# A change to a kernel

A Trainium2 kernel in raw Bass. Each change is traced through the code before it is run; then its result is given, and at the end why.

## The inputs

From the reference program:

~~~python
kernel_name = 'mk_cond_resid_d4_seqx_r4_9261a8'
~~~

The reference program's inputs, by name, type and shape:

~~~text
x: float32 [8, 256, 256]
cond_1024: float32 [8, 256]
L0_cond_W_z: float32 [256, 256]
L0_cond_U_z: float32 [256, 256]
L0_cond_C_z: float32 [256, 256]
L0_cond_b_z: float32 [256]
L0_cond_W_r: float32 [256, 256]
L0_cond_U_r: float32 [256, 256]
L0_cond_C_r: float32 [256, 256]
L0_cond_b_r: float32 [256]
L0_cond_W: float32 [256, 256]
L0_cond_U: float32 [256, 256]
L0_cond_C: float32 [256, 256]
L0_cond_b: float32 [256]
L1_cond_W_f: float32 [256, 256]
L1_cond_b_f: float32 [256]
L1_cond_W_i: float32 [256, 256]
L1_cond_b_i: float32 [256]
L1_cond_W_h: float32 [256, 256]
L1_cond_b_h: float32 [256]
L2_cond_Wk: float32 [256, 768]
L2_cond_Wr: float32 [256, 768]
L3_cond_gate_w: float32 [768, 4]
L3_cond_gate_b: float32 [4]
L3_cond_time_w: float32 [256, 8]
L3_cond_time_b: float32 [8]
L3_cond_ew1: float32 [4, 256, 1024]
L3_cond_eb1: float32 [4, 1024]
L3_cond_ew2: float32 [4, 1024, 256]
L3_cond_eb2: float32 [4, 256]
L3_cond_sw1: float32 [256, 1024]
L3_cond_sb1: float32 [1024]
L3_cond_sw2: float32 [1024, 256]
L3_cond_sb2: float32 [256]
~~~

## The kernel

This version passes the check below. Parts that the changes do not touch are left out, as marked.

~~~python
from contextlib import ExitStack
import concourse.bass as bass
from concourse import mybir
F32 = mybir.dt.float32
F16 = mybir.dt.float16
ACT = mybir.ActivationFunctionType
ALU = mybir.AluOpType
AX_X = mybir.AxisListType.X
P = 128
B, T, D = 8, 256, 256
K = D // P
TOK = B * T
SPLIT_SCALE = 64.0
UNSCALE = 1.0 / SPLIT_SCALE
EPS = 1e-8
E = 4
HID = 1024
FC = HID // P
TS = 16
TC = TS * B
N_TILES = T // TS
LAST_UP = TS - 2
MAX_BLOCKS = -(-(E + 1) * FC // (LAST_UP + 1))
CH = 8
CC = CH * B
PAIR = 2 * CH
LAST_UP = TS - 2
NT = 512
N_LOADS = TOK // NT
L_HEAD = T // 3
L_PROPRIO = T - 2 * L_HEAD
CUTS = [0, *sorted((L_HEAD % TS, 2 * L_HEAD % TS)), TS]
HEAD, WRIST = range(0, L_HEAD // TS), range(-(-L_HEAD // TS), 2 * L_HEAD // TS)
def networks(tile):
    masked = [1 + 2] if tile in HEAD else [1 + 1] if tile in WRIST else []
    return [m for m in range(E + 1) if m not in masked]
PIECE = 256
UNIT = 3 * PIECE
N_STAGE = 2
W1_PIECES = 3 * K * D // PIECE
BY_POOL = (1, 3, 6, 8, 11, 13)
ROUTED = 4
IN_LATE = 16 * 8
DOUBLED = K * D
SPLIT = 2 * 3 * K * D + 2 * (E + 1) * K * HID
N_PIECES = W1_PIECES + SPLIT // PIECE
N_UNITS = -(-N_PIECES // 3)
def build(nc, xT, condT, w0, u0, c0, b0, b1, split, gate_w, time_w, small_b, eb1, eb2,
          ident, bsel, lower, mask_tok, out):
    with ExitStack() as ctx:
        def sb(name, shape, dt=F32):
            return ctx.enter_context(nc.sbuf_tensor(name, shape, dt))
        def sem(name):
            return ctx.enter_context(nc.semaphore(name))
        X = sb("X", [P, K, TOK])
        pre = sb("pre", [P, 3 * K * TOK])
        bufG, bufI = (pre[:, i * K * TOK:(i + 1) * K * TOK].rearrange("p (j t) -> p j t", t=T) for i in range(2))
        temps = [2 * K * TOK]
        def temp(n):
            temps[0] += n
            return pre[:, temps[0] - n:temps[0]]
        f_c, i_c, c_c, sum_c, norm_f, norm_i = (temp(K * CC).rearrange("p (k n) -> p k n", k=K) for _ in range(6))
        decay_m, decay_a, decay = (temp(K * B * (CH + 1)).rearrange("p (j t) -> p j t", t=CH + 1) for _ in range(3))
        I = temp(P)
        x1_parts = temp(K * CC).bitcast(F16).rearrange("p (h k n) -> p h k n", h=2, k=K)
        rows_y = pre[:, :].rearrange("p (t c) -> p t c", c=3 * K * B)
        rows_last = sb("rows_last", [P, T, K * B])
        x_parts = sb("x_parts", [P, 2, 2, K, CC], F16)
# ... lines 69 to 71 left out
        U0h, U0l, W1h, W1l, W0h, W0l = (early[:, i, :].rearrange("p (g k n) -> p g k n", g=3, k=K) for i in range(6))
        late = early[:, :, :].rearrange("p i n -> p (i n)").bitcast(F32)
        G = late[:, 0:2 * MAX_BLOCKS * TC].rearrange("p (c j n) -> p c j n", c=2, n=TC)
# ... lines 75 to 80 left out
        WR, WK = (0, 1, 2), (5 + 2 * (E + 1) * K * HID // DOUBLED, 3, 4)
# ... lines 82 to 104 left out
        zeros, eps, mark = sb("zeros", [P, T]), sb("eps", [P, 1]), sb("mark", [P, 8])
# ... lines 106 to 121 left out
        bank = [ctx.enter_context(nc.psum_tensor(f"bank{i}", [P, 512], F32)) for i in range(8)]
        in_w0, in_u0, in_small, in_late = sem("in_w0"), sem("in_u0"), sem("in_small"), sem("in_late")
        in_eb2 = sem("in_eb2")
        in_x = [sem(f"in_x{i}") for i in range(N_LOADS)]
# ... lines 126 to 134 left out
        rh_hi_ready, rh_32_ready, rh_lo_ready = sem("rh_hi_ready"), sem("rh_32_ready"), sem("rh_lo_ready")
        h_hi_ready, h_32_ready, h_lo_ready = sem("h_hi_ready"), sem("h_32_ready"), sem("h_lo_ready")
        zh_ready, x1_added = sem("zh_ready"), sem("x1_added")
        last_info, suffix_ready, weighted_ready = sem("last_info"), sem("suffix_ready"), sem("weighted_ready")
        x1_ready, last_psum, last_gates, last_norm, last_decay, sgc_ready, hidden_ready = (sem(n) for n in (
            "x1_ready", "last_psum", "last_gates", "last_norm", "last_decay", "sgc_ready", "hidden_ready"))
        x2_double, x2_hi, x2_parts, x3_hi = sem("x2_double"), sem("x2_hi"), sem("x2_parts"), sem("x3_hi")
# ... lines 142 to 165 left out
        def piece_scale(n):
            doubled = isinstance(n, int) and (n in (W1_PIECES, W1_PIECES + 1) or n >= N_PIECES - 2)
            return SPLIT_SCALE * (2 if doubled else 1)
        def chunk_pieces(t0, c):
            if c == 0:
                return list(range(W1_PIECES))
            n = [t0 * 3 // CH + 3 + j if isinstance(t0, int) else t0 * 3 // CH + (3 + j) for j in range(3)]
            return [i for i in n if not isinstance(i, int) or i < N_PIECES]
        HI_STEPS = lambda c: (0, 1, 2, 3, 4, 5) if c == 0 else (0, 1, 5)
        LO_PLACES = lambda c: tuple((u, 0) for u in range(1, 7)) if c == 0 else ((0, 1), (5, 0), (7, 0))
        @block.sync
        def _(sp):
            sp.dma_start(stage_w0, w0).then_inc(in_w0, 16)
            for i in range(N_LOADS):
                cols = slice(i * NT, (i + 1) * NT)
                sp.dma_start(X[:, :, cols], xT[:, :, cols]).then_inc(in_x[i], 16)
                if i == 0:
                    sp.dma_start(stage_c0, c0).then_inc(in_small, 16)
                    for dst, src in ((cond[:, :, :], condT), (b0s[:, :], b0), (I[:, :], ident)):
                        sp.dma_start(dst, src).then_inc(in_small, 16)
                    sp.dma_start(stage_u0, u0).then_inc(in_u0, 16)
            for dst, src in ((b1s[:, :], b1), (eb1s[:, :], eb1), (gws[:, :, :], gate_w),
                             (tws[:, :, :], time_w), (sbb[:, :], small_b), (low[:, :], lower), (bs[:, :], bsel),
                             (mtok[:, :, :], mask_tok)):
                sp.dma_start(dst, src).then_inc(in_late, 16)
            for n in range(N_UNITS):
                if n >= N_STAGE:
                    sp.wait_ge(stage_free, 3 * (n - N_STAGE + 1))
                m = min(UNIT, W1_PIECES * PIECE + SPLIT - n * UNIT)
                sp.dma_start(stage[:, n % N_STAGE, 0:m], split[:, n * UNIT:n * UNIT + m]).then_inc(staged[n % N_STAGE], 16)
            sp.wait_ge(hh_psum, T)
            sp.dma_start(eb2b, eb2).then_inc(in_eb2, 16)
            for r in range(N_TILES):
                if r in BY_POOL:
                    sp.wait_ge(pool_out_ready, BY_POOL.index(r) + 1)
                else:
                    sp.wait_ge(out_ready, r + 1 - sum(i < r for i in BY_POOL))
                sp.dma_start(out[:, r * TS:(r + 1) * TS, :].rearrange("b t d -> t b d"),
                             rows_last[:, r * TS:(r + 1) * TS, :].rearrange("p t c -> p (t c)")).then_inc(out_done, 16)
            sp.wait_ge(out_done, 16 * N_TILES)
        flat3 = lambda t: t.rearrange("p a c -> p (a c)")
        def halves(t):
            return t.rearrange("p (k b) -> p k b", k=K)
        def routed_rows(t0, m):
            if m < E:
                return flat3(rows_y[:, bass.ds(t0, TS), :])[:, (m - 1) * D:m * D]
            return flat3(rows_last[:, bass.ds(t0, TS), :])
# ... lines 213 to 253 left out
        def project(out_, wh, wl, m, parts, start):
            cols = slice(m * P, (m + 1) * P)
            for k in range(K):
                for n, (w, h) in enumerate(((wh, 0), (wl, 0), (wh, 1))):
                    last = nc.tensor.matmul(out_, w[:, k, cols], parts[:, h, k, :].rearrange("p (t b) -> p t b", b=B),
                                            start=start and k == 0 and n == 0, stop=False, skip_group_check=True)
            return last
        chunk_bank = lambda n: bank[n][:, 0:CC * K].rearrange("p (t m b) -> p t m b", t=CH, m=K)
        RZH = [[chunk_bank(2 * g + c) for g in range(3)] for c in range(2)]
        GF, O = ([bank[n][:, 0:CH * gates * K * 2 * B].rearrange("p (t g h b) -> p t g h b", t=CH, h=2, b=B) for n in banks]
                 for gates, banks in ((2, (2, 3)), (1, (4, 7))))
        P1 = [bank[6 + n][:, 0:CC].rearrange("p (t b) -> p t b", b=B) for n in range(2)]
        L1_ORDER = ((0, 0), (1, 0), (0, 1), (1, 1), (2, 0), (2, 1))
        def gate_products(psum, wh, wl, a, gate, part, blocks=range(K)):
            for m in blocks:
                for k in range(K):
                    for w in ((wh, wl) if part == "hi" else (wh,)):
                        last = nc.tensor.matmul(psum[:, m, :], w[:, gate, k, m * P:(m + 1) * P], a[:, k * B:(k + 1) * B],
                                                start=False, stop=False, skip_group_check=True)
            return last
        def blocks_of(s, nets):
            blocks = [(p, m, f) for p, m in enumerate(nets) for f in range(FC)]
            n = LAST_UP + 1
            return blocks[s * len(blocks) // n:(s + 1) * len(blocks) // n] if 0 <= s < n else []
# ... lines 278 to 293 left out
        def _(pe):
# ... lines 295 to 301 left out
            def condition0(c, g):
                for h in range(2):
                    v = v0_parts[:, h:h + 1, g * K * B:(g + 1) * K * B]
                    nc.tensor.matmul(bank[2 * g + c % 2][:, 0:CC * K].rearrange("p (t n) -> p t n", t=CH), I64[:, :],
                                     v.broadcast_to([P, CH, K * B]), start=h == 0, stop=False, skip_group_check=True)
            def project0(c, g, m):
                project(RZH[c % 2][g][:, :, m, :], W0h[:, g], W0l[:, g], m, x_parts[:, c % 2], start=False)
            def project1(n):
                g, m = L1_ORDER[n]
                return project(P1[n % 2], W1h[:, g], W1l[:, g], m, x1_parts, start=True)
            def chunk0(t0, c):
                for u in range(CH):
                    t = t0 + u
                    R, Z, H = (RZH[c % 2][g][:, u] for g in range(3))
                    h16 = hs16[:, :, 1]
                    pe.wait_ge(h_hi_ready, t + 1)
                    gate_products(R, U0h, U0l, h16, 0, "hi")
                    pe.wait_ge(h_lo_ready, t + 1)
                    gate_products(R, U0h, U0l, hl_, 0, "lo").then_inc(r_psum, 1)
                    gate_products(Z, U0h, U0l, h16, 1, "hi")
                    gate_products(Z, U0h, U0l, hl_, 1, "lo").then_inc(z_psum, 1)
                    ahead = c < T // CH - 1
                    if ahead and 1 <= u <= 3 * K:
                        project0(c + 1, (u - 1) // K, (u - 1) % K)
                    pe.wait_ge(rh_hi_ready, t + 1)
                    gate_products(H, U0h, U0l, rhh, 2, "hi")
                    pe.wait_ge(rh_lo_ready, t + 1)
                    gate_products(H, U0h, U0l, rhl, 2, "lo").then_inc(hh_psum, 1)
                    if ahead and u < 2:
                        for g in ((0, 1), (2,))[u]:
                            condition0(c + 1, g)
                    if c >= 1 and 1 <= u <= 3 * K:
                        if c == 1 and u == 1:
                            pe.wait_ge(stage_free, W1_PIECES)
                        project1(u - 1)
# ... lines 337 to 349 left out
            for c in range(T // CH - 2, T // CH):
                chunk0(c * CH, c)
            pe.wait_ge(x1_ready, 1)
            for n in range(3 * K):
                if n >= 1:
                    pe.wait_ge(last_gates, n)
                project1(n).then_inc(last_psum, 1)
            def project2(c, n):
                g, m = divmod(n, K)
                banks, at = (GF, n) if g < 2 else (O, m)
                project(banks[c % 2][:, :, at, 0, :], gate_at(Sh, WK[g]), gate_at(Sl, WK[g]), m, x_parts[:, c % 2],
                        start=at == 0)
            def step2(t, s):
                c, u = divmod(s, CH)
                step_gf, step_o = GF[c % 2][:, u], O[c % 2][:, u]
                def low_weights(psum, gate, blocks):
                    for m in blocks:
                        for k in range(K):
                            nc.tensor.matmul(psum[:, (gate % 2) * K + m, 0, :], gate_at(Sl, WR[gate])[:, k, m * P:(m + 1) * P],
                                             hh_[:, k * B:(k + 1) * B], start=False, stop=False, skip_group_check=True)
                def high_weights(psum, gate):
                    for m in range(K):
                        for k in range(K):
                            last = nc.tensor.matmul(psum[:, (gate % 2) * K + m], gate_at(Sh, WR[gate])[:, k, m * P:(m + 1) * P],
                                                    h_parts[:, :, k * B:(k + 1) * B], start=False, stop=False,
                                                    skip_group_check=True)
                    return last
                pe.wait_ge(s_hi_ready, t + 1)
                low_weights(step_gf, 0, range(K))
                low_weights(step_gf, 1, range(K))
                low_weights(step_o, 2, range(1))
                pe.wait_ge(s_lo_ready, t + 1)
                high_weights(step_gf, 0)
                high_weights(step_gf, 1).then_inc(gf_psum, 1)
                low_weights(step_o, 2, range(1, K))
                high_weights(step_o, 2).then_inc(o_psum, 1)
                if 1 <= u <= 3 * K:
                    if u == 1:
                        pe.wait_ge(x2_parts, t + (2 * CH - u))
                    project2(c + 1, u - 1)
# ... lines 390 to 440 left out
            def tile(t0, nets, parity):
                for s in range(TS):
                    step2(t0 + s, s)
                    step3(t0 + s, s, nets, x3_parts[:, 1 - parity])
# ... lines 445 to 453 left out
        def _(act):
            nc.scalar.preload_act_table(ACT.Sigmoid)
            act.wait_ge(in_w0, 16)
            nc.scalar.activation(flat4(W0h), stage_w0, ACT.Identity, scale=SPLIT_SCALE).then_inc(w0_hi, 1)
            act.wait_ge(in_small, 64)
            nc.scalar.activation(sgc[:, :, :], cond[:, :, :], ACT.Sigmoid).then_inc(sgc_ready, 1)
            act.wait_ge(in_u0, 16)
            nc.scalar.activation(flat4(U0h), stage_u0, ACT.Identity, scale=SPLIT_SCALE).then_inc(u0_hi, 1)
            def gate1(n):
                g, m = L1_ORDER[n]
                dst = (f_c, i_c, c_c)[g][:, m, :].rearrange("p (t b) -> p t b", b=B)
                return nc.scalar.activation(dst, P1[n % 2], ACT.Sigmoid if g < 2 else ACT.Identity,
                                            bias=b1s[:, g * K + m:g * K + m + 1], scale=UNSCALE)
            def guarded(dst):
                src = norm_f[:, :, :].rearrange("p k (t b) -> p k b t", b=B)
                return nc.scalar.activation(dst.rearrange("p (k b) t -> p k b t", k=K), src, ACT.Identity, bias=eps[:, 0:1])
            def split_high(n, t0, c, j):
                unit = j // 3 if c == 0 else (c + 1) % N_STAGE
                if j % 3 == 0:
                    act.wait_ge(staged[unit], 16 if c == 0 else t0 + 16 + CH * (c % 2))
                nc.scalar.activation(piece(n)[0], stage[:, unit, j % 3 * PIECE:(j % 3 + 1) * PIECE], ACT.Identity,
                                     scale=piece_scale(n)).then_inc(split_hi, CH)
            def chunk0(t0, c):
                for u in range(CH):
                    t = t0 + u
                    R, Z, H = (RZH[c % 2][g][:, u].rearrange("p m b -> p (m b)") for g in range(3))
                    act.wait_ge(r_psum, t + 1)
                    nc.scalar.activation(gr[:, :], R, ACT.Sigmoid, scale=UNSCALE).then_inc(r_sig, 1)
                    act.wait_ge(z_psum, t + 1)
                    nc.scalar.activation(fma_m[:, :, 1], Z, ACT.Sigmoid, scale=UNSCALE).then_inc(z_sig, 1)
                    act.wait_ge(hh_psum, t + 1)
                    nc.scalar.activation(fma_ab[:, :, 0], H, ACT.Tanh, scale=UNSCALE).then_inc(hh_tanh, 1)
                    if c >= 1 and u >= 2:
                        if c == 1 and u == 2:
                            act.wait_ge(in_late, IN_LATE)
                        ins = gate1(u - 2)
                        if c == T // CH - 1 and u == CH - 1:
                            ins.then_inc(last_gates, 1)
                    if c >= 2 and u == 2:
                        guarded(decay_m[:, :, 1:])
                    if c >= 2 and u == 3:
                        guarded(bufG[:, :, bass.ds(t0 - 2 * CH, CH)])
                    for j, n in enumerate(chunk_pieces(t0, c)):
                        if HI_STEPS(c)[j] == u:
                            split_high(n, t0, c, j)
            for c in range(2):
                chunk0(c * CH, c)
            with act.Fori(PAIR, T - 2 * PAIR + 1, PAIR) as t0:
                for c in range(2):
                    chunk0(t0 + c * CH, 2 + c)
            for c in range(T // CH - 2, T // CH):
                chunk0(c * CH, c)
            act.wait_ge(last_norm, 1)
            guarded(decay_m[:, :, 1:])
            guarded(bufG[:, :, T - 2 * CH:T - CH]).then_inc(last_decay, 1)
            act.wait_ge(last_info, 1)
            for n in range(3 * K):
                act.wait_ge(last_psum, n + 1)
                gate1(n).then_inc(last_gates, 1)
            nc.scalar.preload_act_table(ACT.Gelu_apprx_tanh)
            act.wait_ge(last_norm, 2)
            guarded(decay_m[:, :, 1:])
            guarded(bufG[:, :, T - CH:T]).then_inc(last_decay, 1)
            def step2(t):
                act.wait_ge(gf_ready, t + 1)
                gates = gf_sum[:, :, :].rearrange("p (g m) b -> p g (m b)", g=2)
                nc.scalar.activation(cell_gates, gates, ACT.Tanh, scale=UNSCALE / 4)
                nc.scalar.activation(cell_add[:, :, 3], gates[:, 0], ACT.Tanh, scale=UNSCALE / 4).then_inc(gf_tanh, 1)
                act.wait_ge(o_ready, t + 1)
                nc.scalar.activation(gz[:, :], flat(o_sum[:, :, :]), ACT.Tanh, scale=UNSCALE / 4).then_inc(o_tanh, 1)
                act.wait_ge(c_ready, t + 1)
                nc.scalar.activation(tcell[:, :], cells[:, :, 4], ACT.Tanh).then_inc(c_tanh, 1)
# ... lines 526 to 537 left out
            def tile(t0, nets, _):
                for s in range(TS):
                    step2(t0 + s)
                    step3(t0 + s, s, nets)
# ... lines 542 to 549 left out
        def _(dve):
            steps = [0]
            def then_wait(ins):
                steps[0] += 1
                ins.then_inc(dve_step, 1)
                dve.wait_ge(dve_step, steps[0])
# ... lines 556 to 560 left out
            then_wait(nc.vector.memset(cell_buf[:, :], 0.0))
            for slot, factor in ((1, -1.0), (3, 1.0), (4, 0.5)):
                nc.vector.memset(cell_mul[:, :, slot], factor)
            nc.vector.memset(decay_m[:, :, :], 0.0)
            then_wait(nc.vector.memset(decay_a[:, :, :], 0.0))
            nc.vector.memset(hs32, 0.0).then_inc(h_32_ready, 1)
            nc.vector.memset(hs16[:, :, :], 0.0).then_inc(h_hi_ready, 1)
            nc.vector.memset(hl_, 0.0).then_inc(h_lo_ready, 1)
# ... lines 569 to 572 left out
            def x0_hi(t, c):
                return nc.vector.tensor_copy(x_parts[:, c % 2, 0], X[:, :, bass.ds(t * B, CC)])
            def x0_lo(t, c):
                return nc.vector.tensor_tensor(x_parts[:, c % 2, 1], X[:, :, bass.ds(t * B, CC)], x_parts[:, c % 2, 0],
                                               ALU.subtract)
# ... lines 578 to 595 left out
            def fma(out_):
                return nc.vector.tensor_tensor_scan(out_, flat3(fma_m), flat3(fma_ab), 0.0,
                                                    ALU.mult, ALU.add)
            def x1_hi(t):
                return nc.vector.tensor_tensor(x1_parts[:, 0], X[:, :, bass.ds(t * B, CC)], halves(zeros[:, 0:K * CC]), ALU.add)
            def x1_lo(t):
                return nc.vector.tensor_tensor(x1_parts[:, 1], X[:, :, bass.ds(t * B, CC)], x1_parts[:, 0], ALU.subtract)
            def gate_sum(k):
                return nc.vector.scalar_tensor_tensor(sum_c[:, k, :], f_c[:, k, :], EPS, i_c[:, k, :], ALU.add, ALU.add)
            def gate_inverse(k):
                return nc.vector.reciprocal(sum_c[:, k, :], sum_c[:, k, :])
            def normal_f():
                return nc.vector.tensor_tensor(norm_f, f_c, sum_c, ALU.mult)
            def normal_i():
                return nc.vector.tensor_tensor(norm_i, i_c, sum_c, ALU.mult)
            by_b = lambda ap: ap.rearrange("p k (t b) -> p k b t", b=B)
            def new_info(t):
                return nc.vector.tensor_tensor(bufI[:, :, bass.ds(t, CH)].rearrange("p (k b) t -> p k b t", k=K),
                                               by_b(norm_i), by_b(c_c), ALU.mult)
            def decay_scan():
                return nc.vector.tensor_tensor_scan(flat3(decay), flat3(decay_m), flat3(decay_a), 0.0, ALU.mult, ALU.add)
            def decay_carry():
                return nc.vector.tensor_copy(decay_a[:, :, 0], decay[:, :, CH])
            def add_decay(t):
                x = by_b(X[:, :, bass.ds(t * B, CC)])
                return nc.vector.tensor_tensor(x, x, decay[:, :, 1:].rearrange("p (k b) t -> p k b t", k=K), ALU.add)
            def split_low(n, t0, c, j):
                unit = j // 3 if c == 0 else (c + 1) % N_STAGE
                hi, lo = piece(n)
                dve.wait_ge(split_hi, (n + 1) * CH if isinstance(n, int) else t0 * 3 + CH * (4 + j))
                nc.vector.scalar_tensor_tensor(lo, stage[:, unit, j % 3 * PIECE:(j % 3 + 1) * PIECE], piece_scale(n), hi,
                                               ALU.mult, ALU.subtract).then_inc(stage_free, 1)
            def between(u, place, t0, c):
                x1, gates, tail, ahead = c >= 1, c >= 1, c >= 2, c < T // CH - 2
                if place == 0:
                    if u == 0 and x1:
                        x1_lo(t0 - CH)
                    if u == 1 and tail:
                        normal_f()
                    if u == 2 and tail:
                        new_info(t0 - 2 * CH)
                    if u == 3 and tail:
                        decay_scan()
                    if u == 4 and gates:
                        gate_sum(0)
                    if u == 5 and tail:
                        decay_carry()
                    if u == 6 and gates:
                        gate_sum(1)
                else:
                    if u == 1 and tail:
                        normal_i()
                    if u == 2 and ahead:
                        x0_hi(t0 + 2 * CH, c)
                    if u == 3 and tail:
                        add_decay(t0 - 2 * CH)
                    if u == 5 and ahead:
                        x0_lo(t0 + 2 * CH, c)
                    if u == 4 and gates:
                        gate_inverse(0)
                    if u == 6 and gates:
                        gate_inverse(1)
                    if u == 7:
                        x1_hi(t0)
                for j, n in enumerate(chunk_pieces(t0, c)):
                    if LO_PLACES(c)[j] == (u, place):
                        split_low(n, t0, c, j)
            def chunk0(t0, c):
                for u in range(CH):
                    t = t0 + u
                    h, new = hs32[:, u % 2, :, 1], hs32[:, (u + 1) % 2]
                    dve.wait_ge(r_sig, t + 1)
                    nc.vector.tensor_tensor(rhh[:, :], gr[:, :], h, ALU.mult).then_inc(rh_hi_ready, 1)
                    nc.vector.tensor_tensor(rh32, gr[:, :], h, ALU.mult).then_inc(rh_32_ready, 1)
                    dve.wait_ge(rh_32_ready, t + 1)
                    nc.vector.tensor_tensor(rhl[:, :], rh32, rhh[:, :], ALU.subtract).then_inc(rh_lo_ready, 1)
                    dve.wait_ge(z_sig, t + 1)
                    nc.vector.scalar_tensor_tensor(fma_ab[:, :, 1], fma_m[:, :, 1], 1.0, h, ALU.subtract, ALU.mult,
                                                   reverse0=True).then_inc(zh_ready, 1)
                    between(u, 0, t0, c)
                    dve.wait_ge(hh_tanh, t + 1)
                    dve.wait_ge(zh_ready, t + 1)
                    fma(flat3(hs16[:, :, :])).then_inc(h_hi_ready, 1)
                    fma(flat3(new)).then_inc(h_32_ready, 1)
                    dve.wait_ge(h_32_ready, t + 2)
                    nc.vector.tensor_tensor(hl_, new[:, :, 1], hs16[:, :, 1], ALU.subtract).then_inc(h_lo_ready, 1)
                    xs = X[:, :, bass.ds(t * B, B)]
                    nc.vector.tensor_tensor(xs, xs, halves(new[:, :, 1]), ALU.add).then_inc(x1_added, 1)
                    if u == CH - 1:
                        dve.wait_ge(x1_added, t + 1)
                    between(u, 1, t0, c)
# ... lines 687 to 693 left out
            for c in range(T // CH - 2, T // CH):
                chunk0(c * CH, c)
            def last_tail(n, t):
                then_wait(normal_i())
                if n == 1:
                    dve.wait_ge(last_gates, 1)
                new_info(t).then_inc(last_info, 1)
                dve.wait_ge(last_decay, n)
                then_wait(decay_scan())
                add_decay(t)
                then_wait(decay_carry())
            normal_f().then_inc(last_norm, 1)
            dve.wait_ge(last_norm, 1)
            x1_lo(T - CH).then_inc(x1_ready, 1)
            last_tail(1, T - 2 * CH)
            dve.wait_ge(last_gates, 1 + 4)
            for k in range(K):
                then_wait(gate_sum(k))
            for k in range(K):
                then_wait(gate_inverse(k))
            normal_f().then_inc(last_norm, 1)
            dve.wait_ge(last_gates, 1 + 3 * K)
            last_tail(2, T - CH)
            rows = lambda k: range(k * B, (k + 1) * B)
            for k in range(K):
                for j in rows(k):
                    ins = nc.vector.tensor_tensor_scan(bufG[:, j, ::-1], bufG[:, j, ::-1], zeros[:, :], 1.0,
                                                       ALU.mult, ALU.add)
                if k == 0:
                    ins.then_inc(suffix_ready, 1)
            ins.then_inc(suffix_ready, 1)
            for k in range(K):
                dve.wait_ge(suffix_ready, k + 1)
                half = slice(k * B, (k + 1) * B)
                nc.vector.tensor_tensor(bufI[:, half, :], bufI[:, half, :], bufG[:, half, :], ALU.mult)\
                    .then_inc(weighted_ready, 1)
            for k in range(K):
                dve.wait_ge(weighted_ready, k + 1)
                for j in rows(k):
                    ins = nc.vector.tensor_tensor_scan(bufI[:, j, :], bufI[:, j, :], zeros[:, :], 0.0, ALU.add, ALU.add)
            then_wait(ins)
            def add_hidden(a, z):
                x = by_b(X[:, :, a * B:z * B])
                ins = nc.vector.tensor_tensor(x, x, bufI[:, :, a:z].rearrange("p (k b) t -> p k b t", k=K), ALU.add)
                ins.then_inc(hidden_ready, z - a)
            for a, z in ((0, CH), (CH, TS)):
                add_hidden(a, z)
                if a == 0:
                    x, (hi, lo) = X[:, :, 0:CC], (x_parts[:, 0, h] for h in range(2))
                    dve.wait_ge(hidden_ready, CH)
                    nc.vector.tensor_scalar(hi, x, 2.0, None, ALU.mult).then_inc(x2_hi, CH)
                    dve.wait_ge(x2_hi, CH)
                    nc.vector.scalar_tensor_tensor(lo, x, 2.0, hi, ALU.mult, ALU.subtract).then_inc(x2_parts, CH)
# ... lines 747 to 759 left out
            def x3_low(t0, a, z, parity):
                hi, lo = (x3_parts[:, parity, h, :, a * B:z * B] for h in range(2))
                nc.vector.tensor_tensor(lo, X[:, :, bass.ds((t0 + a) * B, (z - a) * B)], hi, ALU.subtract)\
                    .then_inc(x3_split, z - a)
            nothing = lambda: None
            def step2(t, s, between, t0, parity):
                c, u = divmod(s, CH)
                def shares(gates, psum):
                    return nc.vector.tensor_reduce(gates[:, :, :], psum[c % 2][:, u].rearrange("p g h b -> p g b h"),
                                                   AX_X, ALU.add)
                dve.wait_ge(gf_psum, t + 1)
                shares(gf_sum, GF).then_inc(gf_ready, 1)
                between()
                dve.wait_ge(o_psum, t + 1)
                shares(o_sum, O).then_inc(o_ready, 1)
                dve.wait_ge(gf_tanh, t + 1)
                nc.vector.tensor_tensor_scan(flat3(cells[:, :, :]), flat3(cell_mul), flat3(cell_add), 0.0,
                                             ALU.mult, ALU.add).then_inc(c_ready, 1)
                dve.wait_ge(c_ready, t + 1)
                nc.vector.tensor_copy(cell_add[:, :, 1:3], cells[:, :, 4:5].broadcast_to([P, K * B, 2]))
                if s == CH + 1:
                    x3_high(t0, 0, CH, parity)
                if s == CH + 2:
                    x3_low(t0, 0, CH, parity)
                if s == TS - 1:
                    x3_high(t0, CH, TS - 1, parity)
                dve.wait_ge(c_tanh, t + 1)
                nc.vector.scalar_tensor_tensor(hh_, gz[:, :], 1.0, tcell[:, :], ALU.add, ALU.mult)\
                    .then_inc(s_hi_ready, 1)
                h = h32[:, s % 2, :]
                nc.vector.scalar_tensor_tensor(h, gz[:, :], 1.0, tcell[:, :], ALU.add, ALU.mult)\
                    .then_inc(s_32_ready, 1)
                dve.wait_ge(s_32_ready, t + 1)
                nc.vector.tensor_tensor(hl_, h, hh_, ALU.subtract).then_inc(s_lo_ready, 1)
                xs = X[:, :, bass.ds(t * B, B)]
                nc.vector.scalar_tensor_tensor(xs, halves(h), 0.5, xs, ALU.mult, ALU.add).then_inc(x3_added, 1)
                if s == TS - 1:
                    dve.wait_ge(x3_added, t + 1)
                    x3_high(t0, TS - 1, TS, parity)
                    dve.wait_ge(x3_hi, t + 1)
                    x3_low(t0, CH, TS, parity)
# ... lines 801 to 830 left out
                    nc.vector.tensor_reduce(halves(sums[:, i * K * B:(i + 1) * K * B]), x[:, :, :, a:z], AX_X, ALU.add)\
                        .then_inc(part_ready, 1)
            for s in range(TS):
                step2(s, s, nothing, 0, 0)
                if s < N_TILES - 1:
                    add_hidden((s + 1) * TS, (s + 2) * TS)
            dve.wait_ge(in_late, IN_LATE)
            dve.wait_ge(in_eb2, 16)
            def tile(t0, nets, parity):
                for s in range(TS):
                    t = t0 + s
                    step2(t, s, lambda: hidden_low(t, s, nets), t0, parity)
                    hidden_high(t, s, nets)
                    if s < len(stretches):
                        stretch_sums(t0 - TS, (s,))
                    finished_rows(t, s, nets, t0 - TS)
            over_tiles(dve, tile)
            nets = networks(N_TILES - 1)
            def tail_blocks(s):
                hidden_high(T + s, s, nets)
                hidden_low(T + s + 1, s + 1, nets)
                finished_rows(T + s, s, nets, T - TS)
# ... lines 853 to 936 left out
def kernel(**inputs):
# ... lines 938 to 941 left out
    def halves_first(w):
        return w.reshape(K, P, -1).transpose(1, 0, 2)
    def columns(*bs):
        return np.concatenate(bs).reshape(-1, P).T
    def gates(*ws):
        return np.stack([halves_first(w) for w in ws], axis=1).reshape(P, -1)
# ... lines 948 to 982 left out
    aps = {n: nc.dram_tensor("in_" + n, a.shape, mybir.dt.from_np(a.dtype), kind="ExternalInput").ap()
           for n, a in arrays.items()}
    out = nc.dram_tensor("out_0", (B, T, D), F32, kind="ExternalOutput").ap()
# ... lines 986 to 989 left out
~~~

## The check

Each version is built for the chip and then run in the instruction-level simulator with its race detector on. The run must end, and the outputs must be finite and agree with the reference within bounds. A version can fail by a data race, a semaphore race, a deadlock, NaN or inf, wrong values, a read of memory that it has not written, or a refusal by the build. The simulator fills memory that was never written with NaN and refuses most reads of bytes that still belong to an earlier tile.

## Change 1, to the kernel above

~~~diff
--- before.py
+++ after.py
@@ -54,13 +54,22 @@
             return ctx.enter_context(nc.semaphore(name))
         X = sb("X", [P, K, TOK])
         pre = sb("pre", [P, 3 * K * TOK])
-        bufG, bufI = (pre[:, i * K * TOK:(i + 1) * K * TOK].rearrange("p (j t) -> p j t", t=T) for i in range(2))
+        bufU = pre[:, K * TOK:2 * K * TOK].rearrange("p (j t) -> p j t", t=T)
         temps = [2 * K * TOK]
         def temp(n):
             temps[0] += n
             return pre[:, temps[0] - n:temps[0]]
-        f_c, i_c, c_c, sum_c, norm_f, norm_i = (temp(K * CC).rearrange("p (k n) -> p k n", k=K) for _ in range(6))
-        decay_m, decay_a, decay = (temp(K * B * (CH + 1)).rearrange("p (j t) -> p j t", t=CH + 1) for _ in range(3))
+        fi_c = temp(2 * K * CC).rearrange("p (g k n) -> p g k n", g=2, k=K)
+        f_c, i_c = fi_c[:, 0], fi_c[:, 1]
+        norm_fi = temp(2 * K * CC).rearrange("p (g k n) -> p g k n", g=2, k=K)
+        norm_f, norm_i = norm_fi[:, 0], norm_fi[:, 1]
+        c_c, sum_c = (temp(K * CC).rearrange("p (k n) -> p k n", k=K) for _ in range(2))
+        decay_m, decay_a, decay, info, kept, one_first = (
+            temp(K * B * (CH + 1)).rearrange("p (j t) -> p j t", t=CH + 1) for _ in range(6))
+        suffix = temp(K * B * (CH + 1) + 1)
+        chunk_f, chunk_one = (temp(K * B * (T // CH)).rearrange("p (j c) -> p j c", c=T // CH) for _ in range(2))
+        later = pre[:, 0:K * B * (T // CH) + 1]
+        later_f = pre[:, 1024:1024 + K * B * (T // CH)].rearrange("p (j c) -> p j c", c=T // CH)
         I = temp(P)
         x1_parts = temp(K * CC).bitcast(F16).rearrange("p (h k n) -> p h k n", h=2, k=K)
         rows_y = pre[:, :].rearrange("p (t c) -> p t c", c=3 * K * B)
@@ -135,7 +144,7 @@
         rh_hi_ready, rh_32_ready, rh_lo_ready = sem("rh_hi_ready"), sem("rh_32_ready"), sem("rh_lo_ready")
         h_hi_ready, h_32_ready, h_lo_ready = sem("h_hi_ready"), sem("h_32_ready"), sem("h_lo_ready")
         zh_ready, x1_added = sem("zh_ready"), sem("x1_added")
-        last_info, suffix_ready, weighted_ready = sem("last_info"), sem("suffix_ready"), sem("weighted_ready")
+        last_info, x0_hi_ready, x1_hi_ready = sem("last_info"), sem("x0_hi_ready"), sem("x1_hi_ready")
         x1_ready, last_psum, last_gates, last_norm, last_decay, sgc_ready, hidden_ready = (sem(n) for n in (
             "x1_ready", "last_psum", "last_gates", "last_norm", "last_decay", "sgc_ready", "hidden_ready"))
         x2_double, x2_hi, x2_parts, x3_hi = sem("x2_double"), sem("x2_hi"), sem("x2_parts"), sem("x3_hi")
@@ -172,7 +181,7 @@
             n = [t0 * 3 // CH + 3 + j if isinstance(t0, int) else t0 * 3 // CH + (3 + j) for j in range(3)]
             return [i for i in n if not isinstance(i, int) or i < N_PIECES]
         HI_STEPS = lambda c: (0, 1, 2, 3, 4, 5) if c == 0 else (0, 1, 5)
-        LO_PLACES = lambda c: tuple((u, 0) for u in range(1, 7)) if c == 0 else ((0, 1), (5, 0), (7, 0))
+        LO_PLACES = lambda c: tuple((u, 0) for u in range(1, 7)) if c == 0 else ((1, 1), (7, 0), (7, 1))
         @block.sync
         def _(sp):
             sp.dma_start(stage_w0, w0).then_inc(in_w0, 16)
@@ -263,6 +272,7 @@
         GF, O = ([bank[n][:, 0:CH * gates * K * 2 * B].rearrange("p (t g h b) -> p t g h b", t=CH, h=2, b=B) for n in banks]
                  for gates, banks in ((2, (2, 3)), (1, (4, 7))))
         P1 = [bank[6 + n][:, 0:CC].rearrange("p (t b) -> p t b", b=B) for n in range(2)]
+        P1_LAST = [bank[6 + n % 2][:, n // 2 * CC:(n // 2 + 1) * CC].rearrange("p (t b) -> p t b", b=B) for n in range(3 * K)]
         L1_ORDER = ((0, 0), (1, 0), (0, 1), (1, 1), (2, 0), (2, 1))
         def gate_products(psum, wh, wl, a, gate, part, blocks=range(K)):
             for m in blocks:
@@ -306,9 +316,9 @@
                                      v.broadcast_to([P, CH, K * B]), start=h == 0, stop=False, skip_group_check=True)
             def project0(c, g, m):
                 project(RZH[c % 2][g][:, :, m, :], W0h[:, g], W0l[:, g], m, x_parts[:, c % 2], start=False)
-            def project1(n):
+            def project1(n, psum=P1 * K * 2):
                 g, m = L1_ORDER[n]
-                return project(P1[n % 2], W1h[:, g], W1l[:, g], m, x1_parts, start=True)
+                return project(psum[n], W1h[:, g], W1l[:, g], m, x1_parts, start=True)
             def chunk0(t0, c):
                 for u in range(CH):
                     t = t0 + u
@@ -351,9 +361,9 @@
                 chunk0(c * CH, c)
             pe.wait_ge(x1_ready, 1)
             for n in range(3 * K):
-                if n >= 1:
-                    pe.wait_ge(last_gates, n)
-                project1(n).then_inc(last_psum, 1)
+                if n == 1:
+                    pe.wait_ge(last_gates, 1)
+                project1(n, P1_LAST).then_inc(last_psum, 1)
             def project2(c, n):
                 g, m = divmod(n, K)
                 banks, at = (GF, n) if g < 2 else (O, m)
@@ -459,14 +469,20 @@
             nc.scalar.activation(sgc[:, :, :], cond[:, :, :], ACT.Sigmoid).then_inc(sgc_ready, 1)
             act.wait_ge(in_u0, 16)
             nc.scalar.activation(flat4(U0h), stage_u0, ACT.Identity, scale=SPLIT_SCALE).then_inc(u0_hi, 1)
-            def gate1(n):
+            def gate1(n, psum=P1 * K * 2):
                 g, m = L1_ORDER[n]
                 dst = (f_c, i_c, c_c)[g][:, m, :].rearrange("p (t b) -> p t b", b=B)
-                return nc.scalar.activation(dst, P1[n % 2], ACT.Sigmoid if g < 2 else ACT.Identity,
+                return nc.scalar.activation(dst, psum[n], ACT.Sigmoid if g < 2 else ACT.Identity,
                                             bias=b1s[:, g * K + m:g * K + m + 1], scale=UNSCALE)
             def guarded(dst):
-                src = norm_f[:, :, :].rearrange("p k (t b) -> p k b t", b=B)
+                src = norm_f.rearrange("p k (t b) -> p k b t", b=B)
                 return nc.scalar.activation(dst.rearrange("p (k b) t -> p k b t", k=K), src, ACT.Identity, bias=eps[:, 0:1])
+            def x0_high(t, c):
+                return nc.scalar.activation(x_parts[:, c % 2, 0], X[:, :, bass.ds(t * B, CC)], ACT.Identity)\
+                    .then_inc(x0_hi_ready, CH)
+            def x1_high(t):
+                return nc.scalar.activation(x1_parts[:, 0], X[:, :, bass.ds(t * B, CC)], ACT.Identity)\
+                    .then_inc(x1_hi_ready, CH)
             def split_high(n, t0, c, j):
                 unit = j // 3 if c == 0 else (c + 1) % N_STAGE
                 if j % 3 == 0:
@@ -481,6 +497,13 @@
                     nc.scalar.activation(gr[:, :], R, ACT.Sigmoid, scale=UNSCALE).then_inc(r_sig, 1)
                     act.wait_ge(z_psum, t + 1)
                     nc.scalar.activation(fma_m[:, :, 1], Z, ACT.Sigmoid, scale=UNSCALE).then_inc(z_sig, 1)
+                    if u == 0 and c >= 1:
+                        act.wait_ge(x1_added, t0)
+                        x1_high(t0 - CH)
+                    if u == 1 and c < T // CH - 2:
+                        if c == 0:
+                            act.wait_ge(in_x[0], 16)
+                        x0_high(t0 + 2 * CH, c)
                     act.wait_ge(hh_psum, t + 1)
                     nc.scalar.activation(fma_ab[:, :, 0], H, ACT.Tanh, scale=UNSCALE).then_inc(hh_tanh, 1)
                     if c >= 1 and u >= 2:
@@ -491,29 +514,29 @@
                             ins.then_inc(last_gates, 1)
                     if c >= 2 and u == 2:
                         guarded(decay_m[:, :, 1:])
-                    if c >= 2 and u == 3:
-                        guarded(bufG[:, :, bass.ds(t0 - 2 * CH, CH)])
                     for j, n in enumerate(chunk_pieces(t0, c)):
                         if HI_STEPS(c)[j] == u:
                             split_high(n, t0, c, j)
             for c in range(2):
                 chunk0(c * CH, c)
+            for i in range(1, N_LOADS):
+                act.wait_ge(in_x[i], 16)
             with act.Fori(PAIR, T - 2 * PAIR + 1, PAIR) as t0:
                 for c in range(2):
                     chunk0(t0 + c * CH, 2 + c)
             for c in range(T // CH - 2, T // CH):
                 chunk0(c * CH, c)
+            act.wait_ge(x1_added, T)
+            x1_high(T - CH)
             act.wait_ge(last_norm, 1)
-            guarded(decay_m[:, :, 1:])
-            guarded(bufG[:, :, T - 2 * CH:T - CH]).then_inc(last_decay, 1)
+            guarded(decay_m[:, :, 1:]).then_inc(last_decay, 1)
             act.wait_ge(last_info, 1)
             for n in range(3 * K):
                 act.wait_ge(last_psum, n + 1)
-                gate1(n).then_inc(last_gates, 1)
+                gate1(n, P1_LAST).then_inc(last_gates, 1)
             nc.scalar.preload_act_table(ACT.Gelu_apprx_tanh)
             act.wait_ge(last_norm, 2)
-            guarded(decay_m[:, :, 1:])
-            guarded(bufG[:, :, T - CH:T]).then_inc(last_decay, 1)
+            guarded(decay_m[:, :, 1:]).then_inc(last_decay, 1)
             def step2(t):
                 act.wait_ge(gf_ready, t + 1)
                 gates = gf_sum[:, :, :].rearrange("p (g m) b -> p g (m b)", g=2)
@@ -561,8 +584,12 @@
             then_wait(nc.vector.memset(cell_buf[:, :], 0.0))
             for slot, factor in ((1, -1.0), (3, 1.0), (4, 0.5)):
                 nc.vector.memset(cell_mul[:, :, slot], factor)
-            nc.vector.memset(decay_m[:, :, :], 0.0)
-            then_wait(nc.vector.memset(decay_a[:, :, :], 0.0))
+            for t in (decay_m, decay_a, info, kept, one_first, chunk_f, chunk_one):
+                ins = nc.vector.memset(t[:, :, :], 0.0)
+            then_wait(ins)
+            nc.vector.memset(one_first[:, :, 0], 1.0)
+            nc.vector.memset(chunk_one[:, :, 0], 1.0)
+            nc.vector.memset(suffix[:, K * B * (CH + 1):], 1.0)
             nc.vector.memset(hs32, 0.0).then_inc(h_32_ready, 1)
             nc.vector.memset(hs16[:, :, :], 0.0).then_inc(h_hi_ready, 1)
             nc.vector.memset(hl_, 0.0).then_inc(h_lo_ready, 1)
@@ -596,22 +623,30 @@
             def fma(out_):
                 return nc.vector.tensor_tensor_scan(out_, flat3(fma_m), flat3(fma_ab), 0.0,
                                                     ALU.mult, ALU.add)
-            def x1_hi(t):
-                return nc.vector.tensor_tensor(x1_parts[:, 0], X[:, :, bass.ds(t * B, CC)], halves(zeros[:, 0:K * CC]), ALU.add)
             def x1_lo(t):
                 return nc.vector.tensor_tensor(x1_parts[:, 1], X[:, :, bass.ds(t * B, CC)], x1_parts[:, 0], ALU.subtract)
             def gate_sum(k):
                 return nc.vector.scalar_tensor_tensor(sum_c[:, k, :], f_c[:, k, :], EPS, i_c[:, k, :], ALU.add, ALU.add)
             def gate_inverse(k):
                 return nc.vector.reciprocal(sum_c[:, k, :], sum_c[:, k, :])
-            def normal_f():
-                return nc.vector.tensor_tensor(norm_f, f_c, sum_c, ALU.mult)
-            def normal_i():
-                return nc.vector.tensor_tensor(norm_i, i_c, sum_c, ALU.mult)
+            def normal():
+                return nc.vector.tensor_tensor(norm_fi, fi_c, sum_c[:, None, :, :].broadcast_to([P, 2, K, CC]), ALU.mult)
             by_b = lambda ap: ap.rearrange("p k (t b) -> p k b t", b=B)
-            def new_info(t):
-                return nc.vector.tensor_tensor(bufI[:, :, bass.ds(t, CH)].rearrange("p (k b) t -> p k b t", k=K),
+            def new_info():
+                return nc.vector.tensor_tensor(info[:, :, 1:].rearrange("p (k b) t -> p k b t", k=K),
                                                by_b(norm_i), by_b(c_c), ALU.mult)
+            def kept_carry():
+                return nc.vector.tensor_tensor(info[:, :, 1], info[:, :, 1], kept[:, :, CH], ALU.add)
+            def kept_scan():
+                return nc.vector.tensor_tensor_scan(flat3(kept), flat3(info), flat3(decay_m), 0.0, ALU.add, ALU.mult)
+            def suffix_scan():
+                return nc.vector.tensor_tensor_scan(suffix[:, K * B * (CH + 1) - 1::-1], flat3(decay_m)[:, ::-1],
+                                                    flat3(one_first)[:, ::-1], 1.0, ALU.mult, ALU.add)
+            suffix_at = lambda n: suffix[:, n:n + K * B * (CH + 1)].rearrange("p (j t) -> p j t", t=CH + 1)
+            def chunk_product(c):
+                return nc.vector.tensor_copy(chunk_f[:, :, bass.ds(c, 1)], suffix_at(0)[:, :, 1:2])
+            def kept_to_end(t):
+                return nc.vector.tensor_tensor(bufU[:, :, bass.ds(t, CH)], kept[:, :, 1:], suffix_at(1)[:, :, 1:], ALU.mult)
             def decay_scan():
                 return nc.vector.tensor_tensor_scan(flat3(decay), flat3(decay_m), flat3(decay_a), 0.0, ALU.mult, ALU.add)
             def decay_carry():
@@ -628,35 +663,41 @@
             def between(u, place, t0, c):
                 x1, gates, tail, ahead = c >= 1, c >= 1, c >= 2, c < T // CH - 2
                 if place == 0:
-                    if u == 0 and x1:
-                        x1_lo(t0 - CH)
+                    if u == 0 and c >= 3:
+                        kept_to_end(t0 - 3 * CH)
                     if u == 1 and tail:
-                        normal_f()
+                        normal()
                     if u == 2 and tail:
-                        new_info(t0 - 2 * CH)
+                        new_info()
                     if u == 3 and tail:
                         decay_scan()
+                    if u == 4 and tail:
+                        suffix_scan()
+                    if u == 5 and tail:
+                        kept_scan()
+                    if u == 6 and gates:
+                        gate_sum(1)
+                    if u == 6 and tail:
+                        decay_carry()
+                else:
+                    if u == 0 and x1:
+                        dve.wait_ge(x1_hi_ready, t0)
+                        x1_lo(t0 - CH)
+                    if u == 2 and ahead:
+                        dve.wait_ge(x0_hi_ready, t0 + CH)
+                        x0_lo(t0 + 2 * CH, c)
+                    if u == 2 and tail:
+                        kept_carry()
+                    if u == 3 and tail:
+                        add_decay(t0 - 2 * CH)
                     if u == 4 and gates:
                         gate_sum(0)
-                    if u == 5 and tail:
-                        decay_carry()
-                    if u == 6 and gates:
-                        gate_sum(1)
-                else:
-                    if u == 1 and tail:
-                        normal_i()
-                    if u == 2 and ahead:
-                        x0_hi(t0 + 2 * CH, c)
-                    if u == 3 and tail:
-                        add_decay(t0 - 2 * CH)
-                    if u == 5 and ahead:
-                        x0_lo(t0 + 2 * CH, c)
-                    if u == 4 and gates:
+                    if u == 4 and tail:
+                        chunk_product((t0 - CH) // CH)
+                    if u == 5 and gates:
                         gate_inverse(0)
                     if u == 6 and gates:
                         gate_inverse(1)
-                    if u == 7:
-                        x1_hi(t0)
                 for j, n in enumerate(chunk_pieces(t0, c)):
                     if LO_PLACES(c)[j] == (u, place):
                         split_low(n, t0, c, j)
@@ -694,49 +735,52 @@
             for c in range(T // CH - 2, T // CH):
                 chunk0(c * CH, c)
             def last_tail(n, t):
-                then_wait(normal_i())
-                if n == 1:
-                    dve.wait_ge(last_gates, 1)
-                new_info(t).then_inc(last_info, 1)
+                then_wait(kept_carry())
                 dve.wait_ge(last_decay, n)
-                then_wait(decay_scan())
-                add_decay(t)
-                then_wait(decay_carry())
-            normal_f().then_inc(last_norm, 1)
+                suffix_scan()
+                decay_scan()
+                then_wait(kept_scan())
+            kept_to_end(T - 3 * CH)
+            normal().then_inc(last_norm, 1)
             dve.wait_ge(last_norm, 1)
+            new_info().then_inc(last_info, 1)
+            dve.wait_ge(last_info, 1)
+            dve.wait_ge(x1_hi_ready, T)
             x1_lo(T - CH).then_inc(x1_ready, 1)
             last_tail(1, T - 2 * CH)
-            dve.wait_ge(last_gates, 1 + 4)
+            then_wait(chunk_product(T // CH - 1))
+            kept_to_end(T - 2 * CH)
+            add_decay(T - 2 * CH)
+            decay_carry()
+            n = K * B * (T // CH)
+            nc.vector.memset(later_f[:, :, T // CH - 1], 1.0)
+            nc.vector.memset(later[:, n:], 1.0)
+            then_wait(nc.vector.tensor_tensor_scan(later[:, n - 1::-1], flat3(chunk_f)[:, ::-1], flat3(chunk_one)[:, ::-1],
+                                                   1.0, ALU.mult, ALU.add))
             for k in range(K):
+                dve.wait_ge(last_gates, 1 + 2 * (k + 1))
                 then_wait(gate_sum(k))
-            for k in range(K):
                 then_wait(gate_inverse(k))
-            normal_f().then_inc(last_norm, 1)
+            normal().then_inc(last_norm, 1)
+            dve.wait_ge(last_norm, 2)
             dve.wait_ge(last_gates, 1 + 3 * K)
+            then_wait(new_info())
             last_tail(2, T - CH)
-            rows = lambda k: range(k * B, (k + 1) * B)
-            for k in range(K):
-                for j in rows(k):
-                    ins = nc.vector.tensor_tensor_scan(bufG[:, j, ::-1], bufG[:, j, ::-1], zeros[:, :], 1.0,
-                                                       ALU.mult, ALU.add)
-                if k == 0:
-                    ins.then_inc(suffix_ready, 1)
-            ins.then_inc(suffix_ready, 1)
-            for k in range(K):
-                dve.wait_ge(suffix_ready, k + 1)
-                half = slice(k * B, (k + 1) * B)
-                nc.vector.tensor_tensor(bufI[:, half, :], bufI[:, half, :], bufG[:, half, :], ALU.mult)\
-                    .then_inc(weighted_ready, 1)
-            for k in range(K):
-                dve.wait_ge(weighted_ready, k + 1)
-                for j in rows(k):
-                    ins = nc.vector.tensor_tensor_scan(bufI[:, j, :], bufI[:, j, :], zeros[:, :], 0.0, ALU.add, ALU.add)
-            then_wait(ins)
+            nc.vector.tensor_tensor(later_f[:, :, 0:T // CH - 1],
+                                    later[:, 1:n + 1].rearrange("p (j c) -> p j c", c=T // CH)[:, :, 1:],
+                                    suffix_at(0)[:, :, 1:2].broadcast_to([P, K * B, T // CH - 1]), ALU.mult)
+            then_wait(kept_to_end(T - CH))
+            def weigh_hidden(a, z):
+                chunks = slice(a // CH, z // CH)
+                u = bufU[:, :, a:z].rearrange("p j (c t) -> p j c t", t=CH)
+                return nc.vector.tensor_tensor(u, u, later_f[:, :, chunks, None].broadcast_to([P, K * B, (z - a) // CH, CH]),
+                                               ALU.mult)
             def add_hidden(a, z):
                 x = by_b(X[:, :, a * B:z * B])
-                ins = nc.vector.tensor_tensor(x, x, bufI[:, :, a:z].rearrange("p (k b) t -> p k b t", k=K), ALU.add)
+                ins = nc.vector.tensor_tensor(x, x, bufU[:, :, a:z].rearrange("p (k b) t -> p k b t", k=K), ALU.add)
                 ins.then_inc(hidden_ready, z - a)
             for a, z in ((0, CH), (CH, TS)):
+                then_wait(weigh_hidden(a, z))
                 add_hidden(a, z)
                 if a == 0:
                     x, (hi, lo) = X[:, :, 0:CC], (x_parts[:, 0, h] for h in range(2))
@@ -831,9 +875,12 @@
                     nc.vector.tensor_reduce(halves(sums[:, i * K * B:(i + 1) * K * B]), x[:, :, :, a:z], AX_X, ALU.add)\
                         .then_inc(part_ready, 1)
             for s in range(TS):
-                step2(s, s, nothing, 0, 0)
+                more = (s + 1) * TS, (s + 2) * TS
+                step2(s, s, (lambda: weigh_hidden(*more)) if s < N_TILES - 1 else nothing, 0, 0)
+                if s == N_TILES - 3:
+                    add_decay(T - CH)
                 if s < N_TILES - 1:
-                    add_hidden((s + 1) * TS, (s + 2) * TS)
+                    add_hidden(*more)
             dve.wait_ge(in_late, IN_LATE)
             dve.wait_ge(in_eb2, 16)
             def tile(t0, nets, parity):
~~~

### Trace

1. The diff, in order.
- Buffers: `bufG` goes, and `bufU` takes `bufI`'s columns 4096:8192 of `pre`. New temps are `fi_c`, `norm_fi`, `info`, `kept`, `one_first`, `suffix`, `chunk_f`, `chunk_one`; `later` and `later_f` lie in columns 0:1536.
- Semaphores: `suffix_ready` and `weighted_ready` go; `x0_hi_ready` and `x1_hi_ready` come.
- `LO_PLACES` moves the low splits.
- PE: `P1_LAST` spreads the last six projections over banks 6 and 7, and all but one `last_gates` wait go.
- ACT: `x0_high` and `x1_high` arrive; the `guarded(bufG...)` calls go.
- DVE setup: new memsets.
- DVE `between`: scans and `kept_to_end` are added, and other work moves.
- DVE tail: `last_tail`, the chunk products and `weigh_hidden` replace the long scans.
- `step2` calls: `weigh_hidden` becomes the between work, and `add_decay(T - CH)` moves to s = 13.

2. Space inside `pre`. Temps in floats, in the printed lines: 256 + 256 + 256 + 6·144 + 145 + 1024 + 128 + 128 = 3057, below the 4096 columns after 8192. `later` ends at 513, before `later_f` at 1024. No new tensor is allocated. Where `stage_w0` and its siblings lie is left out.

3. Algebra of the scans. `kept_scan` gives (info + state)·decay_m, and slot 0 of each 9-wide row resets it to 0. `suffix_scan` writes 143 down to 0, with slot 0 = 1, and `suffix[144]` is memset to 1, so `suffix_at(1)[:, :, 8]` is 1 for every row. `chunk_product((t0 - CH)//CH)` stores the product of chunk q at q + 1. In `later_f`, element q reads `later[32j + q + 2]`, the product of chunks q+1..30, times chunk 31. For q = 30 it reads the next row's 1, or `later[512]` = 1. The algebra is right.

4. x high parts. At c = 1, t0 = 8, ACT waits `x1_added` 8 and increments `x1_hi_ready` by 8; DVE waits for 8 at (0,1), then runs `x1_lo`. PE's `project1(0)` at u = 1 follows `wait_ge(rh_lo_ready, t + 1)`, which DVE increments after `x1_lo`. `x0_high` at c = 0 brings `x0_hi_ready` to 8 = t0 + CH; it reads steps 16..23, inside `in_x[0]` (steps 0..63). For `x_parts[c % 2]`, PE's reads for chunk c ended in chunk c - 1, before the `z_psum` ACT has waited for. Count at the end: `x1_high(T - CH)` brings 256, as `dve.wait_ge(x1_hi_ready, T)` needs. No cycle: ACT issues both before the tanh that DVE waits for later.

5. Same-engine order on DVE. The Trainium skill's VectorE page says DRAIN does not make a read after write safe. Between place 0 and place 1 stands `dve.wait_ge(h_32_ready, t + 2)`; between place 1 and the next place 0 stands `rh_32_ready`. `new_info` (2,0) then `kept_carry` (2,1), `suffix_scan` (4,0) then `chunk_product` (4,1), `gate_sum(0)` (4,1) then `gate_inverse(0)` (5,1) are all separated. At (6,0), `gate_sum(1)` and `decay_carry` share no bytes. For `decay_m`, ACT writes it at u = 2 and DVE reads it from u = 3, after `r_sig`.

6. Split moves. High parts are issued at steps 0, 1, 5 and low parts at (1,1), (7,0), (7,1), each after its `split_hi` wait; counts are unchanged. This closes.

7. Which chunks reach `bufU`? ACT's loop calls `chunk0(t0 + c * CH, 2 + c)` for t0 = 16, 32, ..., 224; the DVE loop header is left out. If it matches, Python sees only c = 2 and 3 there. `if u == 0 and c >= 3: kept_to_end(t0 - 3 * CH)` then runs at chunk 3 (stores 0), chunk 5 (stores 2), ..., chunk 29 (stores 26). At chunk 4, c is 2, so chunk 1 is not stored, and `kept` is overwritten at (5,0). Chunks 30 and 31 store 27 and 28, and the tail stores 29, 30, 31. Odd chunks 1 to 25 would be missing. `weigh_hidden(CH, TS)` would read those columns: memory that was never written if nothing else wrote them, stale data otherwise.

8. The tail handoff from ACT, chunk 31, u = 7 (t = 255). ACT issues the tanh with `.then_inc(hh_tanh, 1)`, then `ins = gate1(u - 2)`, which is `gate1(5)`: g = 2, m = 1, writing `c_c[:, 1, :]`. Its signal is `ins.then_inc(last_gates, 1)`. Old DVE code held `new_info` with `if n == 1: dve.wait_ge(last_gates, 1)`. That line is gone. Which wait replaces it?

9. DVE's path: `wait_ge(hh_tanh, 256)`, the two `fma`, the low part, the X add, `kept_to_end(T - 3 * CH)`, `normal().then_inc(last_norm, 1)`, `dve.wait_ge(last_norm, 1)`, `new_info().then_inc(last_info, 1)`. `last_norm` is DVE's own increment. `hh_tanh` 256 is raised before `gate1(5)`. `between(7, ...)` in chunk 31 has no piece left that would wait on `split_hi`: 31·3 + 3 = 96, while `N_PIECES` = 6 + (3072 + 20480)/256 = 98, so indices 96 and 97 do exist and need checking.

10. Correction: for t0 = 248, `chunk_pieces` gives 96, 97 and drops 98. `HI_STEPS` puts them at u = 0 and 1, and `LO_PLACES` at (1,1) and (7,0). DVE's waits on `split_hi` are therefore met by ACT instructions of u = 0 and 1, both before `gate1(5)` at u = 7. They give no order with it.

11. `new_info` reads `by_b(c_c)`, all of `c_c`. `c_c[:, 0]` from `gate1(4)` at u = 6 is ordered by `r_sig` 256. `c_c[:, 1]` is not. `dve.wait_ge(x1_hi_ready, T)`, which would cover it, stands after `new_info`. PE's wait on `last_gates` 1 guards its bank, not this read. The engines run independent streams, so SBUF write and read are unordered.

12. Remaining places. `P1_LAST`: n = 0, 2, 4 take columns 0, 64, 128 of bank 6, the others those of bank 7. With `start=True` the Trainium skill's PSUM page says only bits of the bank are cleared, and each earlier group is already finished, so its data stays. Could PE writing bank 6 at n = 2 meet ACT reading n = 0 there? `last_gates` 1 no longer separates them: after `last_psum` 1 ACT reads bank 6 once `last_info` is met, while PE goes on to n = 2. The same page calls two engines in one bank × quadrant a collision even at disjoint columns. This is a second possible fault of the same kind.

13. Ranking. The unordered read of `c_c` against `gate1(5)` comes first, and no printed wait orders it on any schedule. The bank sharing in banks 6 and 7 follows. The missing `bufU` chunks would be read only later, in `weigh_hidden`. The forecast is a data race, with a read of memory that was never written or wrong values as the fault behind it.

Verdict before the run: it fails with a data race (chance of passing: 3 in 100).

### Result

The version failed with a data race.

~~~text
RaceCondition: Single-core race (core 0)
READ(pre) without proper synchronization with prior op WRITE(pre) which is Activation instruction #1146, but this READ is only synchronized with Activation instructions through #1145.
Prior Instruction I-12013 : ACT Activation out=[dt.float32@pre_set+8768:[[12288, 128], [1, 64]]] in=[dt.float32@bank7_set:[[512, 128], [1, 64]], dt.float32@b1s_set+5:[[6, 128], [1, 1]], 0.015625, 0] func=ActivationFunctionType.Identity  update:S[last_gates]++1
Current Instruction I-15157 : DVE TensorTensor wait:S[last_norm]>=1 out=[dt.float32@pre_set+9393:[[12288, 128], [9, 16], [1, 8]]] in=[dt.float32@pre_set+8576:[[12288, 128], [64, 2], [1, 8], [8, 8]], dt.float32@pre_set+8704:[[12288, 128], [64, 2], [1, 8], [8, 8]]] op=AluOpType.mult  update:S[last_info]++1
~~~

## Trying a fix

Steps 8 to 11 found it: I-12013, Activation #1146, is `gate1(5)` writing `c_c[:, 1]` at `pre` 8768; I-15157 is the tail's `new_info`, ordered only through #1145. Restore its `last_gates` wait, mend step 12's shared banks, and store every chunk, as step 7 likely needs.

~~~diff
--- before.py
+++ after.py
@@ -362,6 +362,6 @@
             pe.wait_ge(x1_ready, 1)
             for n in range(3 * K):
-                if n == 1:
-                    pe.wait_ge(last_gates, 1)
+                if n >= 1:
+                    pe.wait_ge(last_gates, n)
                 project1(n, P1_LAST).then_inc(last_psum, 1)
             def project2(c, n):
@@ -664,6 +664,6 @@
                 x1, gates, tail, ahead = c >= 1, c >= 1, c >= 2, c < T // CH - 2
                 if place == 0:
-                    if u == 0 and c >= 3:
-                        kept_to_end(t0 - 3 * CH)
+                    if u == 7 and tail:
+                        kept_to_end(t0 - 2 * CH)
                     if u == 1 and tail:
                         normal()
@@ -741,7 +741,7 @@
                 decay_scan()
                 then_wait(kept_scan())
-            kept_to_end(T - 3 * CH)
             normal().then_inc(last_norm, 1)
             dve.wait_ge(last_norm, 1)
+            dve.wait_ge(last_gates, 1)
             new_info().then_inc(last_info, 1)
             dve.wait_ge(last_info, 1)
~~~

`last_gates` reaches 1 without waiting for the tail, so the new wait cannot deadlock. PE's wait for n means gate n - 2 has left the shared bank. At (7,0) `kept` and `suffix` both belong to chunk c - 2, so chunks 0 to 29 are stored with c held at 2 and 3; the tail stores 30 and 31. The left-out later users of `pre` remain the main risk. Chance of passing: 83 in 100.

The patched version passed the check.

The run confirms that the patch clears the race; the bank waits and the moved store were not tested alone, and the patched version was not run on a chip. It cures the fault. The store's move rests on a guess at the left-out DVE loop header. `if n >= 1:` gives up the run-ahead that `P1_LAST` was for, and its separate columns now bring nothing; separate banks would be another place to mend that.

## Why change 1 failed

The deciding rule is in the Trainium skill's architecture page: engines run in parallel and synchronize only through semaphores, and unsynced access to the same memory is a real hazard. A chip could read old `c_c` values too; not run.

The earlier kernel was protected by `if n == 1: dve.wait_ge(last_gates, 1)` ahead of `new_info(t)`. That wait names the right write, because every later increment of the semaphore comes behind ACT's wait on `last_info`.

The trace in hindsight. The forecast of a data race was right. Step 11, prepared by 8 and 9, decided it.

Step 9 says chunk 31 "has no piece left that would wait on `split_hi`"; piece 97 waits at (7,0), as step 10 corrects.

Step 7 rests on the left-out DVE loop header. Its missing odd chunks 1 to 25 are likely but not run; the patched version stores at `if u == 7 and tail`, which leaves no gap under either reading.

Step 12's collision in banks 6 and 7 is not run either; the patched version waits it out with `if n >= 1:`. The results settle neither doubt.

To carry over. When a tail is reordered and a wait goes with the removed block, find for each operand of the moved read the last write by another engine, and a wait before the read, direct or through a chain of waits, that cannot be met until this write has completed.
